# A change to a kernel

A Trainium2 kernel in raw Bass. Each change is traced through the code before it is run; then its result is given, and at the end why.

## The inputs

From the reference program:

~~~python
kernel_name = 'mk_decoder_preln_d2_seqx_r4_52ee72'
~~~

The reference program's inputs, by name, type and shape:

~~~text
x: float32 [2, 512, 512]
ctx_2048: float32 [2, 1024, 512]
L0_attn_Wq: float32 [512, 512]
L0_attn_Wk: float32 [512, 512]
L0_attn_Wv: float32 [512, 512]
L0_attn_Wo: float32 [512, 512]
L0_xattn_wq: float32 [512, 512]
L0_xattn_bq: float32 [512]
L0_xattn_wkv: float32 [1024, 512]
L0_xattn_bkv: float32 [1024]
L0_xattn_wp: float32 [512, 512]
L0_xattn_bp: float32 [512]
L0_ffn_wg: float32 [8, 512]
L0_ffn_w1: float32 [8, 512, 704]
L0_ffn_w2: float32 [8, 352, 512]
L1_attn_w_project: float32 [1536, 512]
L1_attn_w_out: float32 [512, 512]
L1_xattn_q_w: float32 [512, 2048]
L1_xattn_q_b: float32 [2048]
L1_xattn_k_w: float32 [512, 2048]
L1_xattn_k_b: float32 [2048]
L1_xattn_v_w: float32 [512, 2048]
L1_xattn_v_b: float32 [2048]
L1_xattn_ki_w: float32 [512, 2048]
L1_xattn_ki_b: float32 [2048]
L1_xattn_vi_w: float32 [512, 2048]
L1_xattn_vi_b: float32 [2048]
L1_xattn_o_w: float32 [2048, 512]
L1_xattn_o_b: float32 [512]
L1_xattn_nq_s: float32 [2048]
L1_xattn_nkt_s: float32 [2048]
L1_xattn_nki_s: float32 [2048]
L1_ffn_sw1: float32 [2, 512, 352]
L1_ffn_sb1: float32 [2, 352]
L1_ffn_sw2: float32 [2, 352, 512]
L1_ffn_sb2: float32 [2, 512]
L1_ffn_rw1: float32 [32, 512, 352]
L1_ffn_rb1: float32 [32, 352]
L1_ffn_rw2: float32 [32, 352, 512]
L1_ffn_rb2: float32 [32, 512]
L1_ffn_router_w: float32 [512, 32]
L1_ffn_router_b: float32 [32]
~~~

## The kernel

This version passes the check below. Parts that the changes do not touch are left out, as marked.

~~~python
from contextlib import ExitStack
import numpy as np
import concourse.bass as bass
from concourse import mybir
P = 128
B, S, D = 2, 512, 512
T = B * S
NT = T // P
KC = D // P
H = 16
DH = D // H
HPC = P // DH
CTX = 1024
# ... lines 14 to 17 left out
DX = 128
INNER = H * DX
# ... lines 20 to 24 left out
ROUND = 12582912.0
# ... lines 26 to 31 left out
X_AXIS = mybir.AxisListType.X
class Stage:
    def __init__(self, nc, name):
        self.nc, self.name, self.stack, self.sems = nc, name, ExitStack(), []
    def sbuf(self, name, shape, dt=F32):
        return self.stack.enter_context(self.nc.sbuf_tensor(f"{self.name}_{name}", shape, dt))
    def sem(self, name):
        s = self.nc.alloc_semaphore(f"{self.name}_{name}")
        self.sems.append(s)
        return s
# ... lines 42 to 67 left out
def layer_norm(nc, g, name, turn=True, rows_dram=None, prefetch=None):
# ... lines 69 to 73 left out
        xn = st.sbuf("xn", [P, NT, D]) if turn else g.xt[:, :, :].rearrange("p k (a d) -> p (k a) d", d=D)
# ... lines 75 to 127 left out
        ot = qk[:, 0, :, :]
# ... lines 129 to 132 left out
        w_loaded = [st.sem(f"w_loaded{n}") for n in range(3)]
# ... lines 134 to 165 left out
    TERMS = ((0, 0), (1, 0), (0, 1))
    ROWS = len(TERMS) * DH
    DMAS = HPC * len(TERMS)
    def __init__(self, st, qk):
        self.qk = qk
        self.parts = [st.sbuf(f"parts{n}", [P, 4, S], F32R) for n in range(2)]
        self.packed = [st.sbuf(f"packed{n}", [self.ROWS, HPC, 2, S], F32R) for n in range(2)]
        self.high_done, self.low_done = st.sem("high_done"), st.sem("low_done")
        self.packed_in = [st.sem(f"packed_in{n}") for n in range(2)]
# ... lines 175 to 180 left out
    def pack(self, sp, i):
        sp.wait_ge(self.low_done, i + 1)
        for h in range(HPC):
            for r, (qp, kp) in enumerate(self.TERMS):
                sp.dma_start(self.packed[i % 2][r * DH:(r + 1) * DH, h, :, :].bitcast(F32),
                             self.parts[i % 2][h * DH:(h + 1) * DH, qp:3 + kp:2 + kp - qp, :].bitcast(F32)
                             ).then_inc(self.packed_in[i % 2], 16)
# ... lines 188 to 191 left out
    v_made, v_copied = st.sem("v_made"), st.sem("v_copied")
# ... lines 193 to 287 left out
def self_core(nc, g, st, heads, v, ot, masks, spare):
    NI, QB, U = B * KC, S // P, 2 * (S // P)
    N = NI * U
    SKEW, LAG, PR = 3, 2, 6
    SCORE, TURN, VALUE = (0, 2), (4, 5, 6), 7
# ... lines 293 to 295 left out
    nmax, rsum = st.sbuf("nmax", [P, PR, 2]), st.sbuf("rsum", [P, PR, 2])
    rinv = st.sbuf("rinv", [P, PR, 2, 1])
    mask_done = st.sem("mask_done")
    scores, max_done, exp_done = st.sem("scores"), st.sem("max_done"), st.sem("exp_done")
# ... lines 300 to 305 left out
        qb, p = divmod(k, 2)
        return i, qb, p, (qb + 1) * P
    with nc.Block() as block:
# ... lines 309 to 315 left out
            def score(u):
                i, qb, p, n = place(u)
                bank = SCORE[u % 2]
                if u % U == 0:
                    heads.wait_packed(pe, i)
                if u >= 2:
                    pe.wait_ge(exp_done, 2 * (u - 1))
                t = heads.packed[i % 2]
                for h in range(2):
                    nc.tensor.matmul(g.ps[:, bank + h, 0:n], t[:, 2 * p + h, 0, qb * P:n], t[:, 2 * p + h, 1, 0:n],
                                     start=True, stop=False)
                for h in range(2):
                    mm = nc.tensor.matmul(g.ps[:, bank + h, qb * P:n], g.ident16[:, :], mask16[:, :], start=False,
                                          stop=True)
                mm.then_inc(scores, 1)
# ... lines 331 to 351 left out
            def values(i, qb):
                u = U * i + 2 * qb + 1
                b, c = divmod(i, KC)
                at = HPC * ((QB * i + qb) % 2)
                pe.wait_ge(pt_dve, u + 1)
                pe.wait_ge(pt_act, (u + 1) // 2)
                if qb == 0 and i >= 1:
                    pe.wait_ge(ot_done, i)
                for j in range(qb + 1):
                    for h in range(HPC):
                        mm = nc.tensor.matmul(g.ps[h * DH:(h + 1) * DH, VALUE, qb * P:(qb + 1) * P],
                                              v[:, b, j, c * P + h * DH:c * P + (h + 1) * DH],
                                              pt[:, at + h, j * P:(j + 1) * P], start=(j == 0), stop=(j == qb))
                mm.then_inc(pv_done, 1)
# ... lines 366 to 376 left out
        def _(dve):
            nc.vector.tensor_copy(mask16[:, :], masks[:, :]).then_inc(mask_done, 1)
            for u in range(N + SKEW):
                if u < N:
# ... lines 381 to 383 left out
                    nc.vector.tensor_reduce(nmax[:, u % PR, :], g.ps[:, bank:bank + 2, 0:n], X_AXIS, ALU.max,
                                            negate=True).then_inc(max_done, 1)
# ... lines 386 to 388 left out
                if u >= SKEW:
                    i, qb, p, n = place(u - SKEW)
# ... lines 391 to 402 left out
        def _(act):
            def store(i):
                act.wait_ge(pv_done, QB * (i + 1))
                nc.scalar.activation(ot[:, i, :], g.ps[:, VALUE, :], ACT.Copy).then_inc(ot_done, 1)
            for u in range(N + SKEW):
                if u < N:
                    i, qb, p, n = place(u)
                    s = u % PR
                    act.wait_ge(max_done, u + 1)
# ... lines 412 to 414 left out
                    for h in range(2):
                        nc.scalar.activation(prob[:, 2 * s + h, 0:n], g.ps[:, SCORE[u % 2] + h, 0:n], ACT.Exp,
                                             bias=nmax[:, s, h:h + 1], accum_out=rsum[:, s, h:h + 1]).then_inc(exp_done, 1)
                if u < N and u % U == 3 and u // U + 2 < NI:
                    heads.wait_packed(act, u // U)
                    heads.high(nc, u // U + 2)
                if u >= SKEW and (u - SKEW) % 2 == 1:
                    i, qb, p, n = place(u - SKEW)
                    tile = QB * i + qb
# ... lines 424 to 426 left out
                    nc.scalar.activation(pt[:, HPC * (tile % 2) + 3, 0:n], g.ps[:, TURN[1], 0:n],
                                         ACT.Copy).then_inc(pt_act, 1)
                if u % U == SKEW + LAG and u >= U and u < N:
                    store(u // U - 1)
            store(NI - 1)
        @block.gpsimd
        def _(pool):
            for u in range(N):
                i, qb, p, n = place(u)
                s = u % PR
# ... lines 437 to 528 stand in the diff
                    pe.wait_ge(taken, 2 * i)
# ... lines 530 to 570 stand in the diff
                if step >= STEPS:
                    act.wait_ge(pv_made, step - STEPS + 1)
                nc.scalar.activation(probs[:, HPC * (step % STEPS) + h, :], g.ps[:, 4 + h % 2, :],
                                     ACT.Exp).then_inc(exp_done, 1)
            def take(i):
                act.wait_ge(pv_made, nkt * (i + 1))
                if i >= 1:
# ... lines 578 to 613 stand in the diff
                part = slice(n * P, (n + 1) * P)
                nc.vector.reciprocal(total[:, part], total[:, part]).then_inc(inverted, 1)
            def norm(i):
# ... lines 617 to 660 stand in the diff
    w_int = [st.sbuf("wq_int", [P, KC, D], BF16), st.sbuf("wp_int", [P, KC, D], BF16)]
    wqt = st.sbuf("wqt", [P, KC, D], BF16)
    wts = [wqt, wpt]
# ... lines 664 to 670 stand in the diff
    scale = st.sbuf("scale", [P, NT + 2 * KC])
    inv = st.sbuf("inv", [P, NT + 2 * KC])
    diag = st.sbuf("diag", [P, 2, P])
    xs_row = st.sbuf("xs_row", [P, T])
    bqs, bks = st.sbuf("bqs", [P, KC]), st.sbuf("bks", [P, KC])
    bqss = st.sbuf("bqss", [P, KC])
    bv = st.sbuf("bv", [P, D])
    qs = rounded
    raw, low = st.sbuf("raw", [P, HELD, S]), st.sbuf("low", [P, HELD, S], F32R)
    high = st.sbuf("high", [P, HELD, S], F32R)
    high_done, low_done = st.sem("high_done"), st.sem("low_done")
    stored = [st.sem(f"stored{n}") for n in range(HELD)]
    w_loaded = [st.sem("wq_loaded"), st.sem("wp_loaded")]
    wkv_loaded, b_loaded = st.sem("wkv_loaded"), st.sem("b_loaded")
    ctx_loaded = [st.sem(f"ctx_loaded{n}") for n in range(RING)]
    tops, scaled, inverted, shifted, clipped = (st.sem("tops"), st.sem("scaled"), st.sem("inverted"),
                                                st.sem("shifted"), st.sem("clipped"))
    ints = st.sem("ints")
    turned, turned_done = st.sem("turned"), st.sem("turned_done")
    diag_done, row_made, row_done = st.sem("diag_done"), st.sem("row_made"), st.sem("row_done")
    q_made, q_scaled, q_done, bias_done = st.sem("q_made"), st.sem("q_scaled"), st.sem("q_done"), st.sem("bias_done")
    k_made, k_done, v_made, v_done = st.sem("k_made"), st.sem("k_done"), st.sem("v_made"), st.sem("v_done")
    jobs = [(w_rows[0][:, c, :], w_int[0][:, c, :], c) for c in range(KC)]
    jobs += [(xn[:, t, :], x_int[:, t, :], KC + t) for t in range(NT)]
    jobs += [(w_rows[1][:, c, :], w_int[1][:, c, :], KC + NT + c) for c in range(KC)]
    NJ = len(jobs)
    def load_chunk(sp, n):
        sp.dma_start(ctx[:, n % RING, :, :], ctxt[:, n * 512:(n + 1) * 512].rearrange("(k p) n -> p k n", p=P)
                     ).then_inc(ctx_loaded[n % RING], 16)
    def load_first(sp):
        sp.dma_start(wkv[:, :, 0:D], wkvt[:, 0:D].rearrange("(k p) n -> p k n", p=P)).then_inc(wkv_loaded, 16)
        load_chunk(sp, 0)
        sp.dma_start(bks[:, :], bk_cols).then_inc(b_loaded, 16)
        sp.dma_start(bqs[:, :], bq_cols).then_inc(b_loaded, 16)
        sp.dma_start(bv[:, :], bkv[D:2 * D].partition_broadcast(P)).then_inc(b_loaded, 16)
        sp.dma_start(wkv[:, :, D:2 * D], wkvt[:, D:2 * D].rearrange("(k p) n -> p k n", p=P)).then_inc(wkv_loaded, 16)
        for n, src in enumerate((wq, wp)):
# ... lines 708 to 741 stand in the diff
                    pool.wait_ge(stored[u % HELD], 32 * (u // HELD))
                nc.gpsimd.tensor_tensor(low[:, u % HELD, :], raw[:, u % HELD, :], high[:, u % HELD, :],
                                        ALU.subtract).then_inc(low_done, 1)
        @block.vector
        def _(dve):
            def round_rows(first, n, group):
                for j in range(first, first + n):
                    nc.vector.tensor_reduce(top[:, j:j + 1], jobs[j][0], X_AXIS, ALU.max,
                                            apply_absolute_value=True).then_inc(tops, 1)
                dve.wait_ge(tops, first + n)
                nc.vector.tensor_scalar(scale[:, first:first + n], top[:, first:first + n], 1.0 / 127.0, 1e-8,
                                        ALU.mult, ALU.max).then_inc(scaled, 1)
                dve.wait_ge(scaled, group + 1)
                nc.vector.reciprocal(inv[:, first:first + n], scale[:, first:first + n]).then_inc(inverted, 1)
                dve.wait_ge(inverted, group + 1)
                for j in range(first, first + n):
                    if j >= 2:
                        dve.wait_ge(ints, j - 1)
                    nc.vector.tensor_scalar(rounded[:, j % 2, :], jobs[j][0], inv[:, j:j + 1], ROUND, ALU.mult,
                                            ALU.add).then_inc(shifted, 1)
# ... lines 762 to 800 stand in the diff
                if u >= HELD:
                    act.wait_ge(low_done, u - HELD + 1)
                    act.wait_ge(stored[u % HELD], 32 * (u // HELD))
                return raw[:, u % HELD, :]
            def keep_high(u):
# ... lines 806 to 844 stand in the diff
            act.wait_ge(bias_done, 1)
# ... lines 846 to 859 stand in the diff
                    mm = nc.tensor.matmul(g.ps[:, m % 4, :], wkv[:, k, c * P:(c + 1) * P], ctx[:, n % RING, k, :],
                                          start=(k == 0), stop=(k == KC - 1))
                mm.then_inc(k_made, 1)
            def value(n, t):
                m = 4 * n + t
                if m >= 2:
                    pe.wait_ge(v_done, m - 1)
                for k in range(KC):
# ... lines 868 to 902 stand in the diff
                    pe.wait_ge(q_scaled, j - 3)
                for k in range(KC):
# ... lines 905 to 910 stand in the diff
    rounded = st.sbuf("rounded", [P, NT, D])
    top, scale, inv = st.sbuf("top", [P, NT]), st.sbuf("scale", [P, NT]), st.sbuf("inv", [P, NT])
    diag = st.sbuf("diag", [P, KC, P])
    ws_row, bps = st.sbuf("ws_row", [P, D]), st.sbuf("bps", [P, D])
    y = st.sbuf("y", [P, 2, D])
    b_loaded, diag_done, row_made, row_done = st.sem("b_loaded"), st.sem("diag_done"), st.sem("row_made"), st.sem("row_done")
    rows, tops, scaled, inverted = st.sem("rows"), st.sem("tops"), st.sem("scaled"), st.sem("inverted")
    shifted, clipped, ints = st.sem("shifted"), st.sem("clipped"), st.sem("ints")
    turned, turned_done, made, y_done, added = (st.sem("turned"), st.sem("turned_done"), st.sem("made"),
                                                st.sem("y_done"), st.sem("added"))
    biased = st.sem("biased")
    with nc.Block() as block:
# ... lines 923 to 926 left out
        def _(pool):
            pool.wait_ge(b_loaded, 16)
            for t in range(NT):
                nc.gpsimd.tensor_tensor(g.x[:, t, :], g.x[:, t, :], bps[:, :], ALU.add).then_inc(biased, 1)
        def project(pe, t):
            pe.wait_ge(turned_done, t + 1)
            if t >= 2:
                pe.wait_ge(y_done, t - 1)
            for k in range(KC):
                mm = nc.tensor.matmul(g.ps[:, 2 + t % 2, :], oqt[:, t, k, :], wpt[:, k, :], start=(k == 0),
# ... lines 937 to 1011 left out
    top = st.sbuf("top", [P, NT])
    total, inv = st.sbuf("total", [P, NT]), st.sbuf("inv", [P, NT])
    at, atf = st.sbuf("at", [P, NT, 8], U32), st.sbuf("atf", [P, NT, 8])
    ksum, kinv = st.sbuf("ksum", [P, NT]), st.sbuf("kinv", [P, NT])
    part = st.sbuf("part", [P, NT, experts])
    iota = st.sbuf("iota", [P, experts])
    loaded, made, exped, step = st.sem("loaded"), st.sem("made"), st.sem("exped"), st.sem("step")
# ... lines 1019 to 1077 left out
def shared_expert(nc, g, st, a, e, share, pool_work=None, top_k=0, add_picks=None, out=None):
    NF, HALF = len(FCH), NT // 2
# ... lines 1080 to 1089 left out
    stored = st.sem("stored")
# ... lines 1091 to 1164 left out
    earlier = st.sbuf("earlier", [P, P])
# ... lines 1166 to 1176 left out
    row = st.sbuf("row", [1, blocks])
    zeros = st.sbuf("zeros", [P, blocks])
    loaded, step, ranked, zeroed = st.sem("loaded"), st.sem("step"), st.sem("ranked"), st.sem("zeroed")
# ... lines 1180 to 1248 left out
    rows = st.sbuf("rows", [blocks, P])
# ... lines 1250 to 1264 left out
def experts_by_block(nc, g, st, w1, w2, b1_cols, gated, blocks, block_row, index, rows_dram, y_dram):
    NF = len(FCH)
    W1 = 2 * F if gated else F
    R = 4
# ... lines 1269 to 1280 left out
    w_loaded = [st.sem(f"w_loaded{n}") for n in range(R)]
# ... lines 1282 to 1333 left out
            def turn(i, s, free):
                j = R * i + s
                pe.wait_ge(xg_loaded[s], 16 * i + 16)
                if free:
                    pe.wait_ge(xt_done, j - 1)
                for k in range(KC):
                    mm = nc.tensor.transpose(g.ps[:, s % 2, k * P:(k + 1) * P], xg[:, s, k * P:(k + 1) * P], g.ident[:, :])
                mm.then_inc(x_turned, 1)
# ... lines 1342 to 1384 left out
            def store(i, s):
                j = R * i + s
                act.wait_ge(y_done, j + 1)
                act.dma_start(y_dram[bass.ds(j * P, P), :], y[:, s, :]).then_inc(y_stored[s], 16)
# ... lines 1389 to 1446 left out
def combine(nc, g, st, top_k, places, best, y_dram, last=None):
    RING = 8
    rows = st.sbuf("rows", [P, RING, D])
# ... lines 1450 to 1496 left out
        share = st.sbuf("share", [P, 1])
# ... lines 1498 to 1515 left out
        def scatter(pool, _=None):
# ... lines 1517 to 1566 left out
def cross_attention1(nc, g, name, a):
    NKT = CTX // P
    k_dram = nc.dram_tensor("k_raw", (B * H, P, CTX), F32, kind="Internal").ap()
    q_dram = nc.dram_tensor("q_raw", (B * H, P, S), F32, kind="Internal").ap()
# ... lines 1571 to 1582 left out
        ot = st.sbuf("ot", [P, B * H, S])
# ... lines 1584 to 1618 left out
def project_kq1(nc, g, st, a, ctx_high, ctx_low, k_dram, q_dram, rk, rq, k_scale):
    UH = 6
    EVEN = NIMG // 2 * 2
    NEXT = 3
    NS = B * CTX + T
# ... lines 1624 to 1629 left out
    bias = st.sbuf("bias", [P, 2, 3])
# ... lines 1631 to 1633 left out
    sums = g.xt[:, 0:NS // T, :].rearrange("p k n -> p (k n)")
# ... lines 1635 to 1638 left out
    w_loaded = st.sem("w_loaded")
    ctx_loaded = [st.sem(f"ctx_loaded{n}") for n in range(2)]
# ... lines 1641 to 1645 left out
    stored = [st.sem(f"stored{n}") for n in range(UH)]
# ... lines 1647 to 1651 left out
    def load_chunk(sp, c):
        sp.dma_start(stage[c % 2], a["ctxt"][:, c * 512:(c + 1) * 512].rearrange("(k p) n -> p k n", p=P)
                     ).then_inc(ctx_loaded[c % 2], 16)
# ... lines 1655 to 1665 left out
            def store(h):
                for u in range(UH):
                    sp.wait_ge(done, UH * h + u + 1)
                    if u < 4:
                        b, half = divmod(u, 2)
                        dst = k_dram[h + b * H, :, half * 512:(half + 1) * 512]
                    else:
                        dst = q_dram[h + (u - 4) * H, :, :]
                    sp.dma_start(dst, raw[:, u, :]).then_inc(stored[u], 16)
# ... lines 1675 to 1839 left out
def project_v1(nc, g, st, a, ctx_high, ctx_low, v_dram):
    NKT = CTX // P
    HG = 512 // DX
    NG = H // HG
    EDGE, REST = divmod(NIMG, P)
    assert REST == 1
    RING = 4
# ... lines 1847 to 1849 left out
    rows = g.xt[:, 0:2, :].rearrange("p k (a n) -> p (k a) n", n=512)
    bias = g.xt[:, 2:4, :].rearrange("p k (a n) -> p k a n", n=512)
# ... lines 1852 to 1854 left out
    stored = [st.sem(f"stored{n}") for n in range(RING)]
# ... lines 1856 to 1868 left out
            def store(n):
                for t in range(UT):
                    b, kb = divmod(t, NKT)
                    sp.wait_ge(done, UT * n + t + 1)
                    sp.dma_start(v_dram[bass.ds(n * HG + b * H, HG), kb, :, :].rearrange("h p d -> p h d"),
                                 rows[:, t % RING, :].rearrange("p (h d) -> p h d", h=HG)).then_inc(stored[t % RING], 16)
# ... lines 1875 to 1953 left out
    NKT, QB = CTX // P, S // P
    HP, U = 2, 2 * QB
    NI = B * H // HP
# ... lines 1957 to 1965 left out
    nmax, rsum, rinv = st.sbuf("nmax", [P, PR, 2]), st.sbuf("rsum", [P, PR, 2]), st.sbuf("rinv", [P, PR, 2])
    kq_loaded = [st.sem(f"kq_loaded{n}") for n in range(HP)]
    v_loaded = [st.sem(f"v_loaded{n}") for n in range(HP)]
    k_done, q_done = st.sem("k_done"), st.sem("q_done")
    scores = st.sem("scores")
    max_done = st.sem("max_done")
    exp_done = st.sem("exp_done")
# ... lines 1973 to 2098 left out
            def store(j, s):
                act.wait_ge(pv_done, j + 1)
                nc.scalar.activation(ot[:, j, :], g.ps[:, 6 + s, :], ACT.Copy).then_inc(ot_done, 1)
# ... lines 2102 to 2152 left out
        stored = st.sem("stored")
# ... lines 2154 to 2165 left out
        g.ident, g.ident16, g.ones = sb("identity", [P, P]), sb("identity16", [P, P], BF16), sb("all_ones", [P, P])
        g.ln_eps, g.rms_eps = sb("ln_eps", [P, 1]), sb("rms_eps", [P, 1])
        g.ps = stack.enter_context(nc.psum_tensor("ps", [P, 8, 512], F32))
# ... lines 2169 to 2243 left out
~~~

## The check

Each version is built for the chip and then run in the instruction-level simulator with its race detector on. The run must end, and the outputs must be finite and agree with the reference within bounds. A version can fail by a data race, a semaphore race, a deadlock, NaN or inf, wrong values, a read of memory that it has not written, or a refusal by the build. The simulator fills memory that was never written with NaN and refuses most reads of bytes that still belong to an earlier tile.

## Change 1, to the kernel above

~~~diff
--- before.py
+++ after.py
@@ -437,92 +437,44 @@
                 pool.wait_ge(rinv_done, u + 1)
                 nc.gpsimd.tensor_tensor(prob[:, 2 * s:2 * s + 2, 0:n], prob[:, 2 * s:2 * s + 2, 0:n],
                                         rinv[:, s, :, 0:1].to_broadcast([P, 2, n]), ALU.mult).then_inc(prob_done, 1)
-def cross_core(nc, g, st, k_parts, q_parts, v, ot):
+def cross_core(nc, g, st, packs, v, ot):
     nkt = CTX // P
     NI, QB = B * KC, S // P
-    KB = nkt * P // S
-    SLOTS = 3
     STEPS = 2
-    TERMS = ((0, 0), (1, 0), (0, 1))
-    KR = len(TERMS) * DH
-    PACK = 16 * 2 * len(TERMS)
-    PCS = HPC * QB
-    EACH = -(-PCS // (nkt - 1))
-    pq = st.sbuf("pq", [P, SLOTS, HPC, S], F32R)
-    pk = st.sbuf("pk", [P, SLOTS, HPC, KB * S], F32R)
+    PCS, KR, SLOTS = packs.PIECES, packs.ROWS, packs.SLOTS
+    SHARES = ((0, 0, 0, 4, 4, 4, 4, 0), (3, 2, 2, 2, 3, 2, 2, 0))
+    for n in range(1, SLOTS):
+        packs.grow(st)
     probs = g.xt[:, :, :].rearrange("p k (a n) -> p (k a) n", n=S)
-    nmax = st.sbuf("nmax", [P, 2, HPC * QB])
-    rows = st.sbuf("rows", [HPC * QB, 2, 2, P], F32R)
     total = st.sbuf("total", [P, S])
-    packed_in = [st.sem(f"packed_in{n}") for n in range(SLOTS)]
-    rows_in = [st.sem(f"rows_in{n}") for n in range(2)]
-    ones_done = st.sem("ones_done")
-    max_made, max_done = st.sem("max_made"), st.sem("max_done")
-    row_turned, row_high, row_low = st.sem("row_turned"), st.sem("row_high"), st.sem("row_low")
     st_made, exp_done = st.sem("st_made"), st.sem("exp_done")
     pv_made, taken = st.sem("pv_made"), st.sem("taken")
     inverted, normed = st.sem("inverted"), st.sem("normed")
-    def piece_bank(i, m):
-        return 2 * (((PCS + 1) * i + m) % 2)
     with nc.Block() as block:
         @block.sync
         def _(sp):
-            def pack(i):
-                s = i % SLOTS
-                if i >= SLOTS:
-                    sp.wait_ge(st_made, HPC * nkt * (i - SLOTS + 1))
-                for r, (qp, kp) in enumerate(TERMS):
-                    sp.dma_start(pq[r * DH:(r + 1) * DH, s, :, :].bitcast(F32),
-                                 q_parts[qp, i, :, :].rearrange("(h p) n -> p h n", p=DH)).then_inc(packed_in[s], 16)
-                    sp.dma_start(pk[r * DH:(r + 1) * DH, s, :, :].bitcast(F32),
-                                 k_parts[kp, i, :, :].rearrange("(h p) n -> p h n", p=DH)).then_inc(packed_in[s], 16)
-            def put_rows(i):
-                sp.wait_ge(row_low, i + 1)
-                for n in range(2):
-                    sp.dma_start(pq[KR + n:KR + n + 1, i % SLOTS, :, :].bitcast(F32),
-                                 rows[:, i % 2, n, :].bitcast(F32)).then_inc(rows_in[i % 2], 16)
-            pack(0)
-            pack(1)
-            put_rows(0)
             for i in range(NI):
-                if i + SLOTS - 1 < NI:
-                    pack(i + SLOTS - 1)
+                for j in ((1, 2) if i == 0 else (i + SLOTS - 1,)):
+                    if j < NI:
+                        if j >= SLOTS:
+                            sp.wait_ge(st_made, HPC * nkt * (j - SLOTS + 1))
+                        packs.pack(sp, j)
                 if i + 1 < NI:
-                    put_rows(i + 1)
+                    packs.put_rows(sp, i + 1)
         @block.tensor
         def _(pe):
-            def piece(i, m):
-                s, bank = i % SLOTS, piece_bank(i, m)
-                if m == 0:
-                    pe.wait_ge(packed_in[s], PACK * (i // SLOTS + 1))
-                    if i >= 1:
-                        pe.wait_ge(max_done, PCS * i)
-                elif m == 1:
-                    if i >= 1:
-                        pe.wait_ge(row_low, i)
-                else:
-                    pe.wait_ge(max_done, PCS * i + m - 1)
-                h, qb = divmod(m, QB)
-                for a in range(KB):
-                    mm = nc.tensor.matmul(g.ps[:, bank + a, :], pq[0:KR, s, h, qb * P:(qb + 1) * P],
-                                          pk[0:KR, s, h, a * S:(a + 1) * S], start=True, stop=True)
-                mm.then_inc(max_made, 1)
-            def turn(i):
-                pe.wait_ge(max_done, PCS * (i + 1))
-                nc.tensor.transpose(g.ps[0:HPC * QB, piece_bank(i, PCS), 0:P], nmax[:, i % 2, :],
-                                    g.ident[:, :]).then_inc(row_turned, 1)
-            def scores(i, kb, pair):
+            def score(i, kb, h):
                 s = i % SLOTS
-                if kb == 0 and pair == 0:
-                    pe.wait_ge(rows_in[i % 2], 32 * (i // 2 + 1))
-                for h in (2 * pair, 2 * pair + 1):
-                    e = HPC * (nkt * i + kb) + h
-                    if e >= 2:
-                        pe.wait_ge(exp_done, e - 1)
-                    nc.tensor.matmul(g.ps[:, 4 + h % 2, :], pk[0:KR + 2, s, h, kb * P:(kb + 1) * P],
-                                     pq[0:KR + 2, s, h, :], start=True, stop=True).then_inc(st_made, 1)
-            def values(i, kb):
-                step = nkt * i + kb
+                if kb == 0 and h == 0:
+                    pe.wait_ge(packs.rows_in[i % 2], 32 * (i // 2 + 1))
+                    pe.wait_ge(packs.ones_done, min(i, SLOTS - 1) + 1)
+                e = HPC * (nkt * i + kb) + h
+                if e >= 2:
+                    pe.wait_ge(exp_done, e - 1)
+                nc.tensor.matmul(g.ps[:, 4 + h % 2, :], packs.pk[s][0:KR + 2, h, kb * P:(kb + 1) * P],
+                                 packs.pq[s][0:KR + 2, h, :], start=True, stop=True).then_inc(st_made, 1)
+            def values(step):
+                i, kb = divmod(step, nkt)
                 b, c = divmod(i, KC)
                 pe.wait_ge(exp_done, HPC * step + HPC)
                 if kb == 0 and i >= 1:
@@ -530,41 +482,36 @@
                 for h in range(HPC):
                     nc.tensor.matmul(g.ps[h * DH:(h + 1) * DH, 6, :], v[:, b, kb, c * P + h * DH:c * P + (h + 1) * DH],
                                      probs[:, HPC * (step % STEPS) + h, :], start=(kb == 0), stop=(kb == nkt - 1))
+            def sums(step):
+                kb = step % nkt
                 for h in range(HPC):
                     mm = nc.tensor.matmul(g.ps[h * DH:(h + 1) * DH, 7, :], g.ones[:, 0:DH],
                                           probs[:, HPC * (step % STEPS) + h, :], start=(kb == 0), stop=(kb == nkt - 1))
                 mm.then_inc(pv_made, 1)
-            for m in range(PCS):
-                piece(0, m)
-            turn(0)
-            for i in range(NI):
-                if i < 2:
-                    pe.wait_ge(ones_done, i + 1)
-                for kb in range(nkt):
-                    ahead = range(min(PCS, EACH * kb), min(PCS, EACH * (kb + 1))) if i + 1 < NI else ()
-                    if i == 0:
-                        for m in ahead:
-                            piece(i + 1, m)
-                    if kb == nkt - 1 and i + 1 < NI:
-                        turn(i + 1)
-                    scores(i, kb, 0)
-                    if i > 0:
-                        for m in ahead:
-                            piece(i + 1, m)
-                    scores(i, kb, 1)
-                    if kb >= 1:
-                        values(i, kb - 1)
-                    elif i >= 1:
-                        values(i - 1, nkt - 1)
-            values(NI - 1, nkt - 1)
+            for step in range(NI * nkt):
+                i, kb = divmod(step, nkt)
+                share = SHARES[min(i, 1)]
+                ahead = list(range(sum(share[:kb]), sum(share[:kb + 1]))) if i + 1 < NI else []
+                if kb == nkt - 1 and i + 1 < NI:
+                    packs.turn(nc, g, pe, i + 1)
+                score(i, kb, 0)
+                score(i, kb, 1)
+                for m in ahead[0:1]:
+                    packs.piece(nc, g, pe, i + 1, m)
+                if step >= 1:
+                    values(step - 1)
+                score(i, kb, 2)
+                score(i, kb, 3)
+                for m in ahead[1:2]:
+                    packs.piece(nc, g, pe, i + 1, m)
+                if step >= 1:
+                    sums(step - 1)
+                for m in ahead[2:]:
+                    packs.piece(nc, g, pe, i + 1, m)
+            values(NI * nkt - 1)
+            sums(NI * nkt - 1)
         @block.scalar
         def _(act):
-            def row(i):
-                act.wait_ge(row_turned, i + 1)
-                if i >= 2:
-                    act.wait_ge(rows_in[i % 2], 32 * (i // 2))
-                nc.scalar.activation(rows[:, i % 2, 0, :], g.ps[0:HPC * QB, piece_bank(i, PCS), 0:P],
-                                     ACT.Copy).then_inc(row_high, 1)
             def exp(i, kb, h):
                 step = nkt * i + kb
                 act.wait_ge(st_made, HPC * step + h + 1)
@@ -578,36 +525,21 @@
                     act.wait_ge(normed, i)
                 nc.scalar.activation(total[:, :], g.ps[:, 7, :], ACT.Copy).then_inc(taken, 1)
                 nc.scalar.activation(ot[:, i, :], g.ps[:, 6, :], ACT.Copy).then_inc(taken, 1)
-            row(0)
             for i in range(NI):
                 for kb in range(nkt):
                     if kb == nkt - 1 and i + 1 < NI:
-                        row(i + 1)
-                    exp(i, kb, 0)
-                    exp(i, kb, 1)
-                    exp(i, kb, 2)
-                    exp(i, kb, 3)
+                        packs.high_row(nc, g, act, i + 1)
+                    for h in range(HPC):
+                        exp(i, kb, h)
                     if kb == 0 and i >= 1:
                         take(i - 1)
             take(NI - 1)
         @block.gpsimd
         def _(pool):
-            nc.gpsimd.memset(pk[KR:KR + 2, 0:1, :, :].bitcast(F32), 1.0).then_inc(ones_done, 1)
-            nc.gpsimd.memset(pk[KR:KR + 2, 1:SLOTS, :, :].bitcast(F32), 1.0).then_inc(ones_done, 1)
+            for n in range(1, SLOTS):
+                packs.put_ones(nc, n)
         @block.vector
         def _(dve):
-            def top(i, m):
-                bank = piece_bank(i, m)
-                dve.wait_ge(max_made, PCS * i + m + 1)
-                if m == 0 and i >= 2:
-                    dve.wait_ge(row_turned, i - 1)
-                nc.vector.tensor_reduce(nmax[:, i % 2, m:m + 1],
-                                        g.ps[:, bank:bank + 2, :].rearrange("p a n -> p (a n)"), X_AXIS,
-                                        ALU.max, negate=True).then_inc(max_done, 1)
-            def row(i):
-                dve.wait_ge(row_high, i + 1)
-                nc.vector.tensor_tensor(rows[:, i % 2, 1, :], g.ps[0:HPC * QB, piece_bank(i, PCS), 0:P],
-                                        rows[:, i % 2, 0, :], ALU.subtract).then_inc(row_low, 1)
             def invert(i, n):
                 if n == 0:
                     dve.wait_ge(taken, 2 * i + 1)
@@ -617,44 +549,112 @@
                 dve.wait_ge(inverted, S // P * (i + 1))
                 dve.wait_ge(taken, 2 * i + 2)
                 nc.vector.tensor_tensor(ot[:, i, :], ot[:, i, :], total[:, :], ALU.mult).then_inc(normed, 1)
-            for m in range(PCS):
-                top(0, m)
-            row(0)
             for i in range(NI):
                 for m in range(PCS if i + 1 < NI else 0):
-                    top(i + 1, m)
+                    packs.top(nc, g, dve, i + 1, m)
                     if i >= 1 and m in (6, 8, 10, 12):
                         invert(i - 1, (m - 6) // 2)
                     if i >= 1 and m == 14:
                         norm(i - 1)
                 if i + 1 < NI:
-                    row(i + 1)
+                    packs.low_row(nc, g, dve, i + 1)
             for i in (NI - 2, NI - 1):
-                for n in range(S // P):
+                for n in range(QB):
                     invert(i, n)
                 norm(i)
+class CrossPacks:
+    SLOTS = 3
+    TERMS = ((0, 0), (1, 0), (0, 1))
+    ROWS = len(TERMS) * DH
+    PIECES = HPC * (S // P)
+    def __init__(self, nc, st):
+        self.k_parts = nc.dram_tensor(st.name + "_k_parts", (2, B * KC, P, CTX), F32, kind="Internal").ap()
+        self.q_parts = nc.dram_tensor(st.name + "_q_parts", (2, B * KC, P, S), F32, kind="Internal").ap()
+        self.pq, self.pk = [], []
+        self.grow(st)
+        self.nmax = st.sbuf("nmax", [P, 2, self.PIECES])
+        self.rows = st.sbuf("rows", [self.PIECES, 2, 2, P], F32R)
+        self.packed_in = [st.sem(f"packed_in{n}") for n in range(self.SLOTS)]
+        self.rows_in = [st.sem(f"rows_in{n}") for n in range(2)]
+        self.max_made, self.max_done = st.sem("max_made"), st.sem("max_done")
+        self.row_turned, self.row_high, self.row_low = st.sem("row_turned"), st.sem("row_high"), st.sem("row_low")
+        self.ones_done = st.sem("ones_done")
+    def grow(self, st):
+        n = len(self.pq)
+        self.pq.append(st.sbuf(f"pq{n}", [self.ROWS + 2, HPC, S], F32R))
+        self.pk.append(st.sbuf(f"pk{n}", [self.ROWS + 2, HPC, CTX], F32R))
+    def put_ones(self, nc, s):
+        nc.gpsimd.memset(self.pk[s][self.ROWS:self.ROWS + 2, :, :].bitcast(F32), 1.0).then_inc(self.ones_done, 1)
+    def pack(self, sp, i):
+        s = i % self.SLOTS
+        for r, (qp, kp) in enumerate(self.TERMS):
+            sp.dma_start(self.pq[s][r * DH:(r + 1) * DH, :, :].bitcast(F32),
+                         self.q_parts[qp, i, :, :].rearrange("(h p) n -> p h n", p=DH)).then_inc(self.packed_in[s], 16)
+            sp.dma_start(self.pk[s][r * DH:(r + 1) * DH, :, :].bitcast(F32),
+                         self.k_parts[kp, i, :, :].rearrange("(h p) n -> p h n", p=DH)).then_inc(self.packed_in[s], 16)
+    def put_rows(self, sp, i):
+        sp.wait_ge(self.row_low, i + 1)
+        for n in range(2):
+            sp.dma_start(self.pq[i % self.SLOTS][self.ROWS + n:self.ROWS + n + 1, :, :].bitcast(F32),
+                         self.rows[:, i % 2, n, :].bitcast(F32)).then_inc(self.rows_in[i % 2], 16)
+    def bank(self, i, m):
+        return 2 * (((self.PIECES + 1) * i + m) % 2)
+    def piece(self, nc, g, pe, i, m):
+        s, bank = i % self.SLOTS, self.bank(i, m)
+        if m == 0:
+            pe.wait_ge(self.packed_in[s], 32 * len(self.TERMS) * (i // self.SLOTS + 1))
+            if i >= 1:
+                pe.wait_ge(self.max_done, self.PIECES * i)
+        elif m == 1:
+            if i >= 1:
+                pe.wait_ge(self.row_low, i)
+        else:
+            pe.wait_ge(self.max_done, self.PIECES * i + m - 1)
+        h, qb = divmod(m, S // P)
+        for a in range(CTX // S):
+            mm = nc.tensor.matmul(g.ps[:, bank + a, :], self.pq[s][0:self.ROWS, h, qb * P:(qb + 1) * P],
+                                  self.pk[s][0:self.ROWS, h, a * S:(a + 1) * S], start=True, stop=True)
+        mm.then_inc(self.max_made, 1)
+    def top(self, nc, g, dve, i, m):
+        bank = self.bank(i, m)
+        dve.wait_ge(self.max_made, self.PIECES * i + m + 1)
+        if m == 0 and i >= 2:
+            dve.wait_ge(self.row_turned, i - 1)
+        nc.vector.tensor_reduce(self.nmax[:, i % 2, m:m + 1], g.ps[:, bank:bank + 2, :].rearrange("p a n -> p (a n)"),
+                                X_AXIS, ALU.max, negate=True).then_inc(self.max_done, 1)
+    def turn(self, nc, g, pe, i):
+        pe.wait_ge(self.max_done, self.PIECES * (i + 1))
+        nc.tensor.transpose(g.ps[0:self.PIECES, self.bank(i, self.PIECES), 0:P], self.nmax[:, i % 2, :],
+                            g.ident[:, :]).then_inc(self.row_turned, 1)
+    def high_row(self, nc, g, act, i):
+        act.wait_ge(self.row_turned, i + 1)
+        if i >= 2:
+            act.wait_ge(self.rows_in[i % 2], 32 * (i // 2))
+        nc.scalar.activation(self.rows[:, i % 2, 0, :], g.ps[0:self.PIECES, self.bank(i, self.PIECES), 0:P],
+                             ACT.Copy).then_inc(self.row_high, 1)
+    def low_row(self, nc, g, dve, i):
+        dve.wait_ge(self.row_high, i + 1)
+        nc.vector.tensor_tensor(self.rows[:, i % 2, 1, :], g.ps[0:self.PIECES, self.bank(i, self.PIECES), 0:P],
+                                self.rows[:, i % 2, 0, :], ALU.subtract).then_inc(self.row_low, 1)
 def cross_attention0(nc, g, name, ctxt, wq, bq_cols, wkvt, bk_cols, bkv, wp, bp):
     xn = g.xt[:, :, :].rearrange("p k (a d) -> p (k a) d", d=D)
     NKT = CTX // P
-    k_parts = nc.dram_tensor(name + "_k_parts", (2, B * KC, P, CTX), F32, kind="Internal").ap()
-    q_parts = nc.dram_tensor(name + "_q_parts", (2, B * KC, P, S), F32, kind="Internal").ap()
     with Stage(nc, name) as st:
         ot = st.sbuf("ot", [P, B * KC, S])
         v = st.sbuf("v", [P, B, NKT, D])
         wpt = st.sbuf("wpt", [P, KC, D], BF16)
         wp_scale = st.sbuf("wp_scale", [P, KC])
+        packs = CrossPacks(nc, st)
         with Stage(nc, name + "_proj") as pr:
-            project_cross0(nc, g, pr, xn, ctxt, wq, bq_cols, wkvt, bk_cols, bkv, wp, ot, k_parts, q_parts, v, wpt,
-                           wp_scale)
+            project_cross0(nc, g, pr, xn, ctxt, wq, bq_cols, wkvt, bk_cols, bkv, wp, ot, packs, v, wpt, wp_scale)
         with Stage(nc, name + "_core") as co:
-            cross_core(nc, g, co, k_parts, q_parts, v, ot)
+            cross_core(nc, g, co, packs, v, ot)
         with Stage(nc, name + "_out") as ou:
             output_cross0(nc, g, ou, ot, wpt, wp_scale, bp)
-def project_cross0(nc, g, st, xn, ctxt, wq, bq_cols, wkvt, bk_cols, bkv, wp, spare, k_parts, q_parts, v, wpt,
-                   wp_scale):
+def project_cross0(nc, g, st, xn, ctxt, wq, bq_cols, wkvt, bk_cols, bkv, wp, spare, packs, v, wpt, wp_scale):
     NKT = CTX // P
     NCH = B * CTX // 512
-    RING, HELD = 2, 3
+    RING, HELD = 2, 2
     KU = B * KC * (CTX // S)
     UNITS = KU + B * KC
     w_rows = [spare[:, 0:KC, :], spare[:, KC:2 * KC, :]]
@@ -664,7 +664,7 @@
     wq_scale = st.sbuf("wq_scale", [P, KC])
     wkv = st.sbuf("wkv", [P, KC, 2 * D])
     ctx = st.sbuf("ctx", [P, RING, KC, 512])
-    x_int = st.sbuf("x_int", [P, NT, D], BF16)
+    x_int = spare[:, 0:KC, :].bitcast(BF16).rearrange("p k (a d) -> p (k a) d", d=D)
     xqt = st.sbuf("xqt", [P, KC, T], BF16)
     rounded = st.sbuf("rounded", [P, 2, D])
     top = st.sbuf("top", [P, NT + 2 * KC])
@@ -708,34 +708,40 @@
             sp.dma_start(w_rows[n][:, :, :], src.rearrange("(c p) n -> p c n", p=P)).then_inc(w_loaded[n], 16)
         load_chunk(sp, 1)
     layer_norm(nc, g, st.name + "_ln", turn=False, prefetch=load_first)
+    EARLY = 2
+    FIRST, JOBS = KC * EARLY, KC + NT
     with nc.Block() as block:
         @block.sync
         def _(sp):
-            def store(u):
-                if u < KU:
-                    n, c = divmod(u, KC)
-                    b, half = divmod(n, CTX // S)
-                    dst = [k_parts[part, b * KC + c, :, half * S:(half + 1) * S] for part in range(2)]
-                else:
-                    c, b = divmod(u - KU, B)
-                    dst = [q_parts[part, b * KC + c, :, :] for part in range(2)]
+            def store(u, dst):
                 sp.wait_ge(high_done, u + 1)
                 sp.dma_start(dst[0], high[:, u % HELD, :].bitcast(F32)).then_inc(stored[u % HELD], 16)
                 sp.wait_ge(low_done, u + 1)
                 sp.dma_start(dst[1], low[:, u % HELD, :].bitcast(F32)).then_inc(stored[u % HELD], 16)
-            for n in range(NCH):
+            def store_key(u, n, c):
+                b, half = divmod(n, CTX // S)
+                store(u, [packs.k_parts[part, b * KC + c, :, half * S:(half + 1) * S] for part in range(2)])
+            for n in range(EARLY):
                 for c in range(KC):
-                    store(KC * n + c)
-                if n + RING < NCH:
-                    sp.wait_ge(k_made, KC * (n + 1))
-                    sp.wait_ge(v_made, 4 * (n + 1))
-                    load_chunk(sp, n + RING)
-            for u in range(KU, UNITS):
-                store(u)
+                    store_key(KC * n + c, n, c)
+            for j in range(B * KC):
+                c, b = divmod(j, B)
+                store(FIRST + j, [packs.q_parts[part, b * KC + c, :, :] for part in range(2)])
             for r in range(HELD):
-                sp.wait_ge(stored[r], 32 * len(range(r, UNITS, HELD)))
+                sp.wait_ge(stored[r], 32 * (FIRST + B * KC) // HELD)
+            packs.pack(sp, 0)
+            for n in range(EARLY, NCH):
+                sp.wait_ge(v_made, 4 * (n - RING + 1))
+                load_chunk(sp, n)
+            for n in range(EARLY, NCH):
+                for c in range(KC):
+                    store_key(B * KC + KC * n + c, n, c)
+            packs.put_rows(sp, 0)
+            for r in range(HELD):
+                sp.wait_ge(stored[r], 32 * UNITS // HELD)
         @block.gpsimd
         def _(pool):
+            packs.put_ones(nc, 0)
             for u in range(UNITS):
                 pool.wait_ge(high_done, u + 1)
                 if u >= HELD:
@@ -762,39 +768,46 @@
                     dve.wait_ge(shifted, j + 1)
                     nc.vector.tensor_scalar(rounded[:, j % 2, :], rounded[:, j % 2, :], ROUND - 127.0, ROUND + 127.0,
                                             ALU.max, ALU.min).then_inc(clipped, 1)
-            def values(n):
-                for t in range(4):
-                    m = 4 * n + t
-                    b, kb = divmod(m, NKT)
-                    dve.wait_ge(v_made, m + 1)
-                    nc.vector.tensor_tensor(v[:, b, kb, :], g.ps[:, 4 + m % 2, :], bv[:, :], ALU.add).then_inc(v_done, 1)
+            def value(m):
+                b, kb = divmod(m, NKT)
+                dve.wait_ge(v_made, m + 1)
+                nc.vector.tensor_tensor(v[:, b, kb, :], g.ps[:, 4 + m % 2, :], bv[:, :], ALU.add).then_inc(v_done, 1)
             dve.wait_ge(b_loaded, 48)
             nc.vector.tensor_scalar(bqss[:, :], bqs[:, :], DH ** -0.5, None, ALU.mult).then_inc(bias_done, 1)
-            values(0)
             dve.wait_ge(w_loaded[0], 16)
             round_rows(0, KC, 0)
-            values(1)
+            nc.vector.tensor_copy(wq_scale[:, :], scale[:, 0:KC]).then_inc(bias_done, 1)
             round_rows(KC, NT, 1)
-            values(2)
-            dve.wait_ge(w_loaded[1], 16)
-            round_rows(KC + NT, KC, 2)
-            nc.vector.tensor_copy(wp_scale[:, :], scale[:, KC + NT:NJ]).then_inc(bias_done, 1)
-            nc.vector.tensor_copy(wq_scale[:, :], scale[:, 0:KC]).then_inc(bias_done, 1)
-            values(3)
             for t in range(NT):
                 if t >= 2:
                     dve.wait_ge(row_made, t - 1)
                 nc.vector.tensor_scalar(diag[:, t % 2, :], g.ident[:, :], scale[:, KC + t:KC + t + 1], None,
                                         ALU.mult).then_inc(diag_done, 1)
-            dve.wait_ge(bias_done, 3)
+            dve.wait_ge(bias_done, 2)
             dve.wait_ge(row_done, 2)
             for j in range(2 * KC):
                 c, b = divmod(j, B)
                 dve.wait_ge(q_made, j + 1)
                 if j >= 2:
                     dve.wait_ge(q_done, j - 1)
+                else:
+                    dve.wait_ge(ints, JOBS)
                 nc.vector.scalar_tensor_tensor(qs[:, j % 2, :], g.ps[:, j % 4, :], wq_scale[:, c:c + 1],
                                                xs_row[:, b * S:(b + 1) * S], ALU.mult, ALU.mult).then_inc(q_scaled, 1)
+            for m in range(4):
+                value(m)
+            dve.wait_ge(w_loaded[1], 16)
+            dve.wait_ge(q_done, 2 * KC)
+            round_rows(JOBS, KC, 2)
+            nc.vector.tensor_copy(wp_scale[:, :], scale[:, JOBS:NJ]).then_inc(bias_done, 1)
+            for m in range(4, 4 * EARLY):
+                value(m)
+            for t in range(4 * EARLY):
+                value(4 * EARLY + t)
+                for m in range(2 * t, 2 * t + 2):
+                    packs.top(nc, g, dve, 0, m)
+            packs.low_row(nc, g, dve, 0)
+            dve.wait_ge(bias_done, 3)
         @block.scalar
         def _(act):
             def held(u):
@@ -806,39 +819,31 @@
                 nc.scalar.activation(high[:, u % HELD, :], raw[:, u % HELD, :], ACT.Copy).then_inc(high_done, 1)
             def key(n, c):
                 m = KC * n + c
+                u = m if n < EARLY else B * KC + m
                 act.wait_ge(k_made, m + 1)
-                nc.scalar.activation(held(m), g.ps[:, m % 4, :], ACT.Identity,
-                                     bias=bks[:, c:c + 1]).then_inc(k_done, 1)
+                nc.scalar.activation(held(u), g.ps[:, m % 4, :], ACT.Identity, bias=bks[:, c:c + 1]).then_inc(k_done, 1)
                 act.wait_ge(k_done, m + 1)
-                keep_high(m)
-            def keys(n):
-                for c in range(KC):
-                    key(n, c)
-            def whole(first, n):
-                for j in range(first, first + n):
-                    act.wait_ge(clipped, j + 1)
-                    nc.scalar.activation(jobs[j][1], rounded[:, j % 2, :], ACT.Copy, bias=-ROUND).then_inc(ints, 1)
+                keep_high(u)
+            def whole(j):
+                act.wait_ge(clipped, j + 1)
+                nc.scalar.activation(jobs[j][1], rounded[:, j % 2, :], ACT.Copy, bias=-ROUND).then_inc(ints, 1)
             def turn(n, dst):
                 act.wait_ge(turned, n + 1)
                 nc.scalar.activation(dst, g.ps[:, 6 + n % 2, 0:256].bitcast(BF16).rearrange("p (k c) -> p k c", k=KC),
                                      ACT.Copy).then_inc(turned_done, 1)
             act.wait_ge(b_loaded, 48)
-            keys(0)
-            whole(0, KC)
-            keys(1)
-            whole(KC, NT)
-            keys(2)
-            whole(KC + NT, KC)
+            for n in range(EARLY):
+                for c in range(KC):
+                    key(n, c)
+                    if n < 1:
+                        whole(c)
+                    else:
+                        whole(KC + 2 * c)
+                        whole(KC + 2 * c + 1)
             for c in range(KC):
                 turn(c, wqt[:, :, c * P:(c + 1) * P])
-                if c % 2 == 1:
-                    key(NCH - 1, c // 2)
             for t in range(NT):
                 turn(KC + t, xqt[:, :, t * P:(t + 1) * P])
-                if t in (1, 3):
-                    key(NCH - 1, 2 + t // 2)
-            for c in range(KC):
-                turn(KC + NT + c, wpt[:, :, c * P:(c + 1) * P])
             for n in range(2):
                 act.wait_ge(row_made, 4 * (n + 1))
                 nc.scalar.activation(xs_row[:, n * 512:(n + 1) * 512], g.ps[:, 4 + n, :], ACT.Copy).then_inc(row_done, 1)
@@ -846,14 +851,24 @@
             for j in range(2 * KC):
                 c, b = divmod(j, B)
                 act.wait_ge(q_scaled, j + 1)
-                nc.scalar.activation(held(KU + j), qs[:, j % 2, :], ACT.Identity, bias=bqss[:, c:c + 1],
+                nc.scalar.activation(held(FIRST + j), qs[:, j % 2, :], ACT.Identity, bias=bqss[:, c:c + 1],
                                      scale=DH ** -0.5).then_inc(q_done, 1)
                 act.wait_ge(q_done, j + 1)
-                keep_high(KU + j)
+                keep_high(FIRST + j)
+            for c in range(KC):
+                whole(JOBS + c)
+            for c in range(KC):
+                turn(JOBS + c, wpt[:, :, c * P:(c + 1) * P])
+            for n in range(EARLY, NCH):
+                for c in range(KC):
+                    key(n, c)
+            packs.high_row(nc, g, act, 0)
         @block.tensor
         def _(pe):
             def key(n, c):
                 m = KC * n + c
+                if n == EARLY:
+                    pe.wait_ge(q_scaled, 2 * KC)
                 if m >= 4:
                     pe.wait_ge(k_done, m - 3)
                 for k in range(KC):
@@ -868,35 +883,27 @@
                     mm = nc.tensor.matmul(g.ps[:, 4 + m % 2, :], ctx[:, n % RING, k, t * P:(t + 1) * P],
                                           wkv[:, k, D:2 * D], start=(k == 0), stop=(k == KC - 1))
                 mm.then_inc(v_made, 1)
-            for n in range(NCH - 1):
-                pe.wait_ge(ctx_loaded[n % RING], 16 * (n // RING + 1))
-                pe.wait_ge(wkv_loaded, 32)
-                for c in range(KC):
-                    key(n, c)
-                for t in range(4):
-                    value(n, t)
-            pe.wait_ge(ctx_loaded[(NCH - 1) % RING], 16 * ((NCH - 1) // RING + 1))
-            for n, (_, whole, _) in enumerate(jobs):
+            def turn(n):
                 pe.wait_ge(ints, n + 1)
                 if n >= 2:
                     pe.wait_ge(turned_done, n - 1)
                 for k in range(KC):
                     mm = nc.tensor.transpose(g.ps[:, 6 + n % 2, 0:256].bitcast(BF16)[:, k * P:(k + 1) * P],
-                                             whole[:, k * P:(k + 1) * P], g.ident16[:, :])
+                                             jobs[n][1][:, k * P:(k + 1) * P], g.ident16[:, :])
                 mm.then_inc(turned, 1)
-                if n % 2 == 0:
-                    if n // 2 < KC:
-                        key(NCH - 1, n // 2)
-                    else:
-                        value(NCH - 1, n // 2 - KC)
+            pe.wait_ge(wkv_loaded, 32)
+            for n in range(EARLY):
+                pe.wait_ge(ctx_loaded[n % RING], 16)
+                for c in range(KC):
+                    key(n, c)
+            for n in range(JOBS):
+                turn(n)
             for t in range(NT):
                 pe.wait_ge(diag_done, t + 1)
-                if t == 0:
-                    pe.wait_ge(v_done, B * NKT)
                 nc.tensor.matmul(g.ps[:, 4 + t // 4, t % 4 * P:(t % 4 + 1) * P], g.ones[:, :], diag[:, t % 2, :],
                                  start=True, stop=True).then_inc(row_made, 1)
-            pe.wait_ge(turned_done, NJ)
-            pe.wait_ge(k_done, KC * NCH)
+            pe.wait_ge(turned_done, JOBS)
+            pe.wait_ge(k_done, FIRST)
             for j in range(2 * KC):
                 c, b = divmod(j, B)
                 if j >= 4:
@@ -905,6 +912,22 @@
                     mm = nc.tensor.matmul(g.ps[:, j % 4, :], wqt[:, k, c * P:(c + 1) * P],
                                           xqt[:, k, b * S:(b + 1) * S], start=(k == 0), stop=(k == KC - 1))
                 mm.then_inc(q_made, 1)
+            pe.wait_ge(row_done, 2)
+            for n in range(EARLY):
+                for t in range(4):
+                    value(n, t)
+            for n in range(JOBS, NJ):
+                turn(n)
+            for n in range(EARLY, NCH):
+                pe.wait_ge(ctx_loaded[n % RING], 32)
+                for c in range(KC):
+                    key(n, c)
+            pe.wait_ge(k_done, KC * NCH)
+            for t in range(4 * EARLY):
+                value(EARLY + t // 4, t % 4)
+                for m in range(2 * t, 2 * t + 2):
+                    packs.piece(nc, g, pe, 0, m)
+            packs.turn(nc, g, pe, 0)
 def output_cross0(nc, g, st, ot, wpt, wp_scale, bp):
     o_int = st.sbuf("o_int", [P, NT, D], BF16)
     oqt = st.sbuf("oqt", [P, NT, KC, P], BF16)
~~~

### Trace

1. Hunks in order (NI=8, nkt=8, PCS=16, NCH=4, KU=16, UNITS=24, FIRST=8, JOBS=12, NJ=16).
- `cross_core` head and SP: state moves into `packs`; `grow` adds slots 1, 2; SP packs 1, 2, then `i+2`.
- Core PE: `values` splits into `values` (bank 6) and `sums` (bank 7, `pv_made`); pieces follow `SHARES`.
- Core ACT, Pool, DVE: the i=0 prologue leaves; `put_ones` for slots 1, 2.
- `CrossPacks`: `pq0`, `pk0`, `nmax`, `rows` and all pack semaphores live in the outer stage.
- `HELD` 3→2; `x_int` aliases `spare[:, 0:KC]`.
- Projection SP, Pool, DVE, ACT, PE: new unit order (keys 0–7, queries 8–15, keys 16–23), `v_done` wait removed before the row matmuls, i=0 prologue appended.

2. Does `x_int` destroy `w_rows[0]` early? The view is [P,4,1024] bf16, regrouped to [P,8,512]; `x_int[:, t]` lies in `w_rows[0][:, t//2]`. The first write, `whole(4)`, waits `clipped >= 5`. That clip sits behind `dve.wait_ge(shifted, j + 1)` = 5 and the `tops` waits, so every read of `w_rows[0]` has completed. `w_rows[1]` is `spare[:, 4:8]`, disjoint.

3. `HELD=2` counts. ACT raises `high_done` in order u=0..7, 8..15 (`FIRST + j`), 16..23 (`B*KC + m`, m=8..15). SP's `store_key(B*KC + KC*n + c)` gives 16 for n=2, c=0 and 23 for n=3, c=3, matching. `held(2)` needs `low_done>=1`, `stored[0]>=32`; `held(23)` needs `stored[1]>=352`. The SP waits are 32·16//2=256 and 32·24//2=384, the full counts per slot. Pool's overwrite of `low` keeps its `stored` wait.

4. Is `pack(0)` reading stored DRAM? It reads `k_parts[*,0]` (chunks 0, 1, c=0: units 0, 4) and `q_parts[*,0]` (unit 8). Both `stored[r]>=256` waits precede it. Packs 1..7 run in the core, after the 384 waits.

5. `ctx` ring. Chunk 2 into slot 0 waits `v_made>=4`, chunk 3 waits 8. The keys of chunks 0, 1 are earlier matmuls, and the Trainium skill, "PSUM — Partial Sum Buffer", states that matmuls complete in program order. PE waits `ctx_loaded>=32` before keys 2, 3, and the second load is issued only after PE passed the wait for 16.

6. Projection banks. Keys 0–7 use banks 0–3 with `k_done>=m-3`. Queries wait `k_done>=8`. Key m=8..11 waits `q_scaled>=8`, so DVE has left banks 0–3. Without the `v_done` wait, the row matmuls are now the first users of banks 4, 5 in this block, and the values follow `pe.wait_ge(row_done, 2)`. `turn(12)` on bank 6 waits `turned_done>=11`, the copy of turn 10. Pieces on banks 0–3 follow `k_done>=16`; piece 0 waits `packed_in[0]>=96` (6 DMAs), piece 2 waits `max_done>=1`, `turn` waits 16 and writes bank(0,16)=0.

7. `qs = rounded`. For j=0, 1 DVE waits `ints>=12`, the last reads of both halves. `round_rows(12,4,2)` follows `q_done>=8`. Groups still run 0, 1, 2, so `shifted`, `clipped`, `ints` count j+1. `bias_done` is now `bqss`=1, `wq_scale`=2, `wp_scale`=3; DVE waits 2 before reading `wq_scale`. ACT's wait for 1 is met by the `bqss` instruction, a whole `round_rows` ahead of the second increment on the FIFO vector queue.

8. Is there a cycle in the projection? ACT alternates `key` and `whole`; DVE job 2 needs `ints>=1`, given after key(0,0). PE issues all eight keys before `turn(0)`, so `turn(2)` (`turned_done>=1`) only awaits ACT's wholes. Later: PE value 6 needs `v_done>=5`, which DVE gives after `round_rows(12..15)`; that needs `ints>=13, 14` from `whole(12)`, `whole(13)`, which ACT runs right after the query loop with no PE dependence. SP reaches `load_chunk(3)` at `v_made=8`, then stores 16 onward, releasing `held(18)`. Tail: PE value 8, pieces 0, 1, value 9 (`v_done>=8`), piece 2; DVE value 8, tops 0, 1. Last trip t=7: value 15 needs `v_done>=14`, piece 15 needs `max_done>=14`. All are reachable.

9. Stage crossing. `put_rows(0)` is not waited for in the projection. Its source `rows`, target `pq0` and `rows_in[0]` belong to the outer stage, and `score(0,0,0)` waits `rows_in[0]>=32`. The `Stage` exit lines are left out. `ones_done` reaches 1 in the projection and 2, 3 in the core; `min(i,2)+1` asks 1, 2, 3. The memset covers partitions 96–97, the packs 0–95.

10. Core PE, `SHARES` sums: 16 and 3+2+2+2+3+2+2=16. Step 1: score 0 needs `exp_done>=3`, score 1 needs 4, `values(0)` needs 4, score 2 needs 5. exp of step 1 has no `pv_made` wait and writes probs slot 1. Step 2: exp waits `pv_made>=1`, raised by `sums(0)` at the end of step 1, which follows `values(0)`, so slot 0 is free of both readers. Last: `values(63)` waits 256, `sums(63)` gives `pv_made=64` for `take(7)`.

11. Does `sums` overwrite bank 7 before `take`? `sums` has no wait of its own. At step 9, `values(8)` waits `taken>=2` and `sums(8)` is issued after it, so both copies are done. `take(0)` waits `pv_made>=8` from `sums(7)` in step 8; scores (1,1,0), (1,1,1) need only `exp_done` 35, 36, raised before `take(0)`. Between `sums(7)` and `values(8)` PE touches banks 0–5 only.

12. Pieces inside step 8: piece(2,0) needs `packed_in[2]>=96`, `max_done>=32`, bank 0; turn(1) used bank 2·(33%2)=2. Piece(2,1) reuses bank 2 after `row_low>=2`, already implied by `rows_in[1]>=32`. `sums(7)` follows, so `invert(0)` at m=6 gets `taken>=1`. `turn(2)` needs top(2,15), after `norm(0)` with `taken>=2`: no loop.

13. Slot reuse. `pack(3)` into slot 0 waits `st_made>=32`, the last score of i=0; `pack(7)` waits 160. `put_rows(3)` comes later on SP, behind that wait. `high_row(2)` waits `rows_in[0]>=32` before rewriting `rows[:,0]`.

14. Space and operands. The projection gains 8+16+2 KiB and loses 8 (`x_int`) plus 6 (`HELD`), net about +12 KiB. Printed tiles: outer 78, projection about 75, `g.x` and `g.xt` 32 by their indexing, near 187 KiB, against about 208 KiB usable per the Trainium skill, "SBUF — State Buffer". The layer-norm tiles are left out, so the total cannot be closed. The core does not grow. Pool touches SBUF only; `low_row` has one PSUM input; the bf16 view starts aligned.

15. Forecast. No step leads to a failure: counts match and every reused bank or slot has an ordering wait. The riskiest new access is ACT's write of `x_int` over `w_rows[0]`, closed by `act.wait_ge(clipped, j + 1)` behind the `shifted` wait; next is `sums` on bank 7, closed by `pe.wait_ge(taken, 2 * i)`. Residual doubt lies in SBUF room and the DMA in flight at the stage end. The version is expected to pass.

Verdict before the run: it passes the check (chance of passing: 80 in 100).

### Result

The version failed with a data race.

~~~text
RaceCondition: Serialization hazard (Pool instruction with Q7 core 0 writing SBUF partitions 96-111 then Pool instruction with Q7 core 6 writing SBUF partitions 96-111): the earlier instruction is Pool instruction #86 and engine Pool is only synchronized with Pool instructions through #85 when the current instruction issues; two Q7 cores both reading, or both writing, the same 16 SBUF partitions at the same time can corrupt data and hang the Pool engine (seen on trn2 hardware). Make the Pool engine wait for the earlier instruction's completion before it issues the current one.
Earlier instruction:
I-3335 :  PL Memset out=[dt.float32@xa0_pk0_set+393216:[[4096, 2], [1, 4096]]] mode=Const constant=1065353216  update:S[xa0_ones_done]++1
Current instruction:
I-3337 :  PL TensorTensor wait:S[xa0_proj_high_done]>=1 out=[dt.float32r@xa0_proj_low_set:[[1024, 128], [1, 512]]] in=[dt.float32@xa0_proj_raw_set:[[1024, 128], [1, 512]], dt.float32r@xa0_proj_high_set:[[1024, 128], [1, 512]]] op=AluOpType.subtract  update:S[xa0_proj_low_done]++1
~~~

## Trying a fix

The message says that Pool Memset #86 can still run when TensorTensor issues; Pool is synchronized only through #85. `packs.put_ones(nc, 0)` sets `pk0` partitions 96-97, and its operand starts at 96, so Q7 core 0 writes there. The `low` subtraction starts at partition 0, so core 6 serves 96-111. Its `pool.wait_ge(high_done, u + 1)` waits on ACT's work, and ACT waits for no memset; queue order does not join the cores. The change moved this memset into the projection, directly before the subtractions. Pool has to wait for `ones_done` of 1 between the two; later subtractions then follow as well. In `cross_core` the two remaining memsets both start at 96 and use the same core, and no printed Pool instruction with another start follows them in that block.

~~~diff
--- before.py
+++ after.py
@@ -743,4 +743,5 @@
         def _(pool):
             packs.put_ones(nc, 0)
+            pool.wait_ge(packs.ones_done, 1)
             for u in range(UNITS):
                 pool.wait_ge(high_done, u + 1)
~~~

The first memset alone raises `ones_done` to 1, and it needs no other engine, so the added wait cannot close a cycle. Every `low` subtraction then issues after the memset has completed. Counts 2 and 3 come later from the core, so PE's `min(i, SLOTS - 1) + 1` still fits. No space is added. What remains is a fault hidden behind this one, such as `put_rows(0)` in flight at the stage end or the left-out SBUF total; a pass is likely. Chance of passing: 86 in 100.

The patched version passed the check.

The run confirms that no further fault stops the check once Pool waits for `ones_done` of 1; the patched version was not run on a chip. The added wait cures the fault. It gives up only the memset's overlap with the first subtractions, and all of the change stays.

## Why change 1 failed

The deciding rule comes from the message: two Q7 cores must not both write, or both read, the same 16 partitions at the same time, even in different tensors. The Trainium skill, "GPSIMD Engine Reference", states that consecutive Pool instructions are no barrier between cores. Before the change, the subtractions had no memset ahead of them in their block and all spanned 128 partitions. The message reports harm on trn2; a chip was not run.

The trace in hindsight. Step 1 never named `packs.put_ones(nc, 0)` in the projection's Pool hunk. Step 9 came closest: "The memset covers partitions 96–97, the packs 0–95." It compared the memset with the DMAs and PE's `ones_done` wait, not with its neighbour on Pool. Step 14's "Pool touches SBUF only" concerns only which memory Pool may access. Neither step checked whether the two neighbouring Pool instructions are ordered, and step 15's "No step leads to a failure" follows from that gap.

The counts rechecked hold: 256, 384, 352, 96, 160, and both `SHARES` sums of 16. Step 15's doubts about SBUF room and the DMA in flight at the stage end did not stop the patched version.

To carry over. When a change puts a GpSimd compute instruction ahead of or behind another whose operands start at a different partition, work out which Q7 core serves each group of 16 partitions in both. Where different cores both write or both read one group, or the later instruction reads what a different core wrote in the earlier one, check that the later one issues after the earlier one has completed. A wait on its semaphore, direct or through another engine's waits, gives that order. The first case holds even when the tensors differ; two instructions in which the same core serves each shared group do not meet this hazard.
